# A change to a kernel

A Trainium2 kernel in raw Bass. Each change is traced through the code before it is run; then its result is given, and at the end why.

## The inputs

From the reference program:

~~~python
kernel_name = 'mk_adj_preln_d1_adj_r2_e262c9'
_drawn_inputs = setup_inputs
def setup_inputs(seed: int=0):
    np.random.seed(seed)
    _w = jnp.asarray
    def _rec_inputs():
        import jax
        import jax.numpy as jnp
        _gk = jax.random.key(seed)
        x = -0.0002422 + 1 * jax.random.normal(jax.random.fold_in(_gk, 1), (64, 128, 512), jnp.float32)
        _w = (1.0 + jnp.arange(128, dtype=jnp.float32)) ** (-0.5)
        _w = _w / _w.mean()
        _pij = jnp.clip(0.03125 * _w[:, None] * _w[None, :], 0.0, 1.0)
        _a = jax.random.uniform(jax.random.fold_in(_gk, 2), (64, 128, 128)) < _pij
        adj = _a.astype(jnp.int32)
        return (x, adj)
    x, adj = _rec_inputs()
    def _L0_gnn_setup():
        import jax, jax.numpy as jnp
        import numpy as np
        IN_DIM = 512
        OUT_DIM = 512
        BATCH = 128
        NUM_OBJS = 100
        key = jax.random.key(seed)
        k1, k2, k3, k4, k5 = jax.random.split(key, 5)
        stdv = 1.0 / np.sqrt(OUT_DIM)
        feature = jax.random.normal(k1, (BATCH, NUM_OBJS, IN_DIM), dtype=jnp.float32)
        graph = jax.random.randint(k2, (BATCH, NUM_OBJS, NUM_OBJS), 0, 2, dtype=jnp.int32)
        weight = jax.random.uniform(k3, (IN_DIM, OUT_DIM), dtype=jnp.float32, minval=-stdv, maxval=stdv)
        wq = jax.random.uniform(k4, (IN_DIM, OUT_DIM), dtype=jnp.float32, minval=-stdv, maxval=stdv)
        wk = jax.random.uniform(k5, (IN_DIM, OUT_DIM), dtype=jnp.float32, minval=-stdv, maxval=stdv)
        return {'feature': feature, 'graph': graph, 'weight': weight, 'wq': wq, 'wk': wk}
    _L0_gnn_all = _L0_gnn_setup()
    _L0_gnn_in = {k: v for k, v in _L0_gnn_all.items() if k in ('weight', 'wq', 'wk')}
    del _L0_gnn_all
    return {'x': x, 'adj': adj, 'L0_gnn_weight': _L0_gnn_in['weight'], 'L0_gnn_wq': _L0_gnn_in['wq'], 'L0_gnn_wk': _L0_gnn_in['wk']}
def setup_inputs(seed=0):
    import zlib
    import numpy as np
    out = dict(_drawn_inputs(seed))
    spreads = {}
    factors = {}
    for name, (base, spread) in spreads.items():
        noise = np.random.default_rng([zlib.crc32(name.encode()), seed]).standard_normal(out[name].shape)
        drawn = base * np.exp(spread * noise) if base else spread * noise
        out[name] = jnp.asarray(drawn.astype(out[name].dtype))
    for name, factor in factors.items():
        out[name] = (out[name] * factor).astype(out[name].dtype)
    return out
~~~

## The kernel

This version passes the check below. Parts that the changes do not touch are left out, as marked.

~~~python
import concourse.bass as bass
from concourse import mybir
from contextlib import ExitStack
def graph_attention_kernel(nc, x, adj, weight, wq, wk, out):
    F32, F16, BF16, I32 = mybir.dt.float32, mybir.dt.float16, mybir.dt.bfloat16, mybir.dt.int32
    ALU = mybir.AluOpType
    ACT = mybir.ActivationFunctionType
    AX = mybir.AxisListType
    B, N, D = x.shape
    K = D // N
    GB = 4
    G = B // GB
    HG, HD, HK = GB // 2, D // 2, K // 2
    UNROLL = 4
    LAST = G - 1
    FIRST = 2
    LOOPED = FIRST + 1
    TURNS = (LAST - 2 - LOOPED) // UNROLL
    REST = range(LOOPED + TURNS * UNROLL, LAST)
    SCALE_STEPS = 7
    W_SHIFT = 12
    WARM = 7
    EPS = 1e-5
    H_SCALE = 2.0 ** 10
    W_TOP = 2.0 ** 13
    T_SCALE = 2.0 ** 15 / (H_SCALE * D * W_TOP)
    P_SCALE = 2.0 ** 14
    EXP_MASK = 0x7F800000
    INV_BITS = float(0x7F000000)
    assert N == 128 and D == 512 and B % GB == 0 and TURNS > 1 and len(REST) >= 2 and LAST % 2
    def later(g):
        return not (isinstance(g, int) and g == 0)
    S1, S2, S3, S4 = range(4)
    T1, T2, T3, T4 = range(4)
    N_P1, N_P5, N_P2, N_P6, N_P7, N_P3, N_P4 = range(1, 8)
    OPERANDS = {N_P1: ((0, 0), (0, 0)), N_P2: ((0, 1), (1, 0)), N_P3: (S4, (1, 1)), N_P4: ((1, 1), T4),
                N_P5: (S1, T1), N_P6: (S2, T2), N_P7: (S3, T3)}
    def made(g, n):
        return 7 * g + (n - 7 * FIRST)
    def made_v(g, n):
        if isinstance(g, int) and g == LAST and n in (N_P2, N_P6):
            n = N_P2 + N_P6 - n
        return made(g, n)
    def done(g, n):
        return 2 * g + (n - 2 * FIRST)
    def sums(g, n):
        return 4 * g + (n - 4 * FIRST)
    def whole(g, n):
        return 4 * g + n
    x_dram = x.rearrange("b n d -> n b d")
    adj_dram = adj.rearrange("b n m -> n b m")
    out_dram = out.rearrange("b n d -> n b d")
    ctx = ExitStack()
    with ctx:
        def sb(name, shape, dt):
            return ctx.enter_context(nc.sbuf_tensor(name, shape, dt))
        def pb(name, shape, dt):
            return ctx.enter_context(nc.psum_tensor(name, shape, dt))
        def sem(name):
            return ctx.enter_context(nc.semaphore(name))
        x_sb = sb("x_sb", [N, UNROLL, GB, D], F32)
# ... lines 62 to 72 left out
        v_hi = sb("v_hi", [N, GB, D], F16)
        v_lo = sb("v_lo", [N, GB, D], F16)
        spare = sb("spare", [N, 4, HG, HD], F32)
        last_out, last_p32 = s32[:, 0].rearrange("p a b -> p (a b)"), s32[:, 1].rearrange("p a (b n) -> p (a b) n", n=N)
        p5_t, p5_v, c22_t, c22_v = (spare[:, k].rearrange("p a b -> p (a b)") for k in range(4))
# ... lines 78 to 89 left out
        wqT = hT_hi[:, 1].rearrange("p a k n -> p (a k n)").bitcast(F32).rearrange("p (k r n) -> p k r n", k=K, r=K)
# ... lines 91 to 105 left out
        out_unscale = sb("out_unscale", [N, 1], F32)
# ... lines 107 to 124 left out
        p_hi = sb("p_hi", [N, GB, N], F16)
        p_lo = sb("p_lo", [N, GB, N], F16)
        bank = [pb(f"bank{k}", [N, D], F32) for k in range(7)]
        s_bank = pb("s_bank", [N, GB, N], F32)
        s_flat = s_bank[:].rearrange("p b n -> p (b n)")
        TA, TB, TE, VA, VB, VE, FREE = range(7)
        M_BANK = [bank[k][:] for k in range(K)]
        def t_bank(g):
            return [bank[k][:] for k in (TB, TE, FREE, TA)] if g == 1 else M_BANK
        def v_bank(g):
            return [bank[k][:] for k in ((TB, TE, TA, FREE) if g == 1 else (VB, VE, FREE, TA))]
        def out_bank(g):
            if isinstance(g, int) and g == 0:
                return [bank[VB][:], bank[VE][:], bank[VA][:], s_flat]
            if isinstance(g, int) and g == LAST:
                return [bank[TB][:], bank[TE][:], bank[TA][:], bank[FREE][:]]
            return [bank[FREE][:], s_flat, bank[TA][:], bank[FREE][:]]
        last_half = [bank[FREE][:, :HD], s_flat[:, :HD]]
        wT_bank = [bank[k][:].rearrange("p (k n) -> p k n", k=K) for k in (VB, VE, VA, TE)]
# ... lines 144 to 147 left out
        stored = [sem(f"stored{s}") for s in range(UNROLL)]
# ... lines 149 to 165 left out
        wqT_filled = sem("wqT_filled")
        wkT_copied = sem("wkT_copied")
        wqT_copied = sem("wqT_copied")
# ... lines 169 to 178 left out
        v_filled = sem("v_filled")
# ... lines 180 to 184 left out
        v_hi_made = sem("v_hi_made")
        t_split = sem("t_split")
        v_split = sem("v_split")
        out_filled = sem("out_filled")
        out_read = sem("out_read")
        out_scaled = sem("out_scaled")
        last_added = sem("last_added")
# ... lines 192 to 214 left out
        p_hi_made = sem("p_hi_made")
        p_split = sem("p_split")
        def turn(i, j):
            return i * (UNROLL // 2) + (j + 1) // 2
        def sum_turn(i, j):
            return i * (UNROLL // 2) + j // 2
        block = ctx.enter_context(nc.Block())
        @block.sync
        def _(sp):
            def load_x(g):
                sp.dma_start(x_sb[:, g % UNROLL], x_dram[:, g * GB:(g + 1) * GB, :]).then_inc(x_loaded[g % UNROLL], 16)
            def load_adj(g):
                sp.dma_start(adj_sb[:, g % 2], adj_dram[:, g * GB:(g + 1) * GB, :]).then_inc(adj_loaded[g % 2], 16)
            def transpose_mask(g):
                s = g % 2
                sp.wait_ge(mask_made, g + 1)
                if g >= 2:
                    sp.wait_ge(scores_read, g - 1)
                sp.dma_start_transpose(maskT[:, s], mask[:, s].rearrange("p b m -> p (b m)")).then_inc(maskT_landed[s], 16)
            def transpose_first(b, n, landed):
                sp.wait_ge(h_hi_made, b + n)
                sp.dma_start_transpose(hT_hi[:, 0, b:b + n].rearrange("p b k n -> p (b k) n"),
                                       hn_hi[:, 0, b:b + n].rearrange("p b d -> p (b d)")).then_inc(landed, 16)
                sp.wait_ge(h_split, b + n)
                sp.dma_start_transpose(hT_lo[:, 0, b:b + n].rearrange("p b k n -> p (b k) n"),
                                       hn_lo[:, 0, b:b + n].rearrange("p b d -> p (b d)")).then_inc(landed, 16)
            def transpose_part(dst, src, s, f, landed):
                sp.dma_start_transpose(dst[:, s, f:f + GB].rearrange("p b k n -> p (b k) n"),
                                       src[:, s, f:f + GB].rearrange("p b d -> p (b d)")).then_inc(landed[s], 16)
            def transpose_h(g):
                if g >= 2:
                    sp.wait_ge(scores_filled, g - 1)
                sp.wait_ge(h_hi_made, GB * (g + 1))
                transpose_part(hT_hi, hn_hi, g % 2, 0, hT_landed)
                sp.wait_ge(h_split, GB * (g + 1))
                transpose_part(hT_lo, hn_lo, g % 2, 0, hT_landed)
            def transpose_sums(g):
                sp.wait_ge(s_hi_made, sums(g, 4))
                transpose_part(hT_hi, hn_hi, g % 2, GB, sT_landed)
                sp.wait_ge(s_split, sums(g, 4))
                transpose_part(hT_lo, hn_lo, g % 2, GB, sT_landed)
            def store(g):
                for b in range(GB):
                    sp.wait_ge(out_read, GB * g + b + 1)
                    sp.dma_start(out_dram[:, g * GB + b:g * GB + b + 1, :],
                                 x_sb[:, g % UNROLL, b:b + 1]).then_inc(stored[g % UNROLL], 16)
            def period(g):
                if g + 1 < G:
                    transpose_h(g + 1)
                    transpose_sums(g + 1)
                store(g - 1)
                if g + 3 < G:
                    sp.wait_ge(stored[(g - 1) % UNROLL], 16 * GB * ((g - 1) // UNROLL + 1))
                    load_x(g + 3)
                if g + 1 < G:
                    transpose_mask(g + 1)
                if g + 3 < G:
                    load_adj(g + 3)
            for r in (0, 2):
                sp.dma_start(wk_sb[:, r], wk[r * N:(r + 1) * N, :]).then_inc(wk_loaded[r], 16)
            for r in range(K):
                sp.dma_start(wq_sb[:, r], wq[r * N:(r + 1) * N, :]).then_inc(wq_loaded[r], 16)
            for b in (0, HG):
                sp.dma_start(x_sb[:, 0, b:b + HG], x_dram[:, b:b + HG, :]).then_inc(x0_loaded[b // HG], 16)
            for k in (0, HK):
                sp.dma_start(w_sb[:, k:k + HK], weight.rearrange("(k p) d -> p k d", p=N)[:, k:k + HK]).then_inc(w_loaded[k // HK], 16)
            load_adj(0)
            load_x(1)
# ... lines 283 to 288 left out
            transpose_mask(0)
            load_adj(2)
            transpose_mask(1)
            load_adj(3)
            sp.wait_ge(mt_summed, 4)
            load_x(3)
            for g in range(1, G):
                period(g)
            for n, b in enumerate((0, 2)):
                sp.wait_ge(out_read, GB * LAST + n + 1)
                sp.dma_start(out_dram[:, GB * LAST + b:GB * LAST + b + 1, :],
                             x_sb[:, LAST % UNROLL, b:b + 1]).then_inc(stored[LAST % UNROLL], 16)
            sp.wait_ge(out_read, B)
            sp.dma_start(out_dram[:, B - 1, HD:], x_sb[:, LAST % UNROLL, GB - 1, HD:]).then_inc(stored[LAST % UNROLL], 16)
            for s in range(UNROLL):
                sp.wait_ge(stored[s], 16 * (B // UNROLL + (s == LAST % UNROLL)))
        @block.gpsimd
        def _(pool):
            nc.gpsimd.memset(ident[:], 0.0).then_inc(ident_zeroed, 1)
            nc.gpsimd.memset(eps[:], EPS).then_inc(consts_made, 1)
            nc.gpsimd.memset(minus_one[:], -1.0).then_inc(consts_made, 1)
            nc.gpsimd.memset(minus_half[:], -0.5).then_inc(consts_made, 1)
            nc.gpsimd.memset(h_scale[:], H_SCALE).then_inc(consts_made, 1)
            nc.gpsimd.memset(ones[:], 1.0).then_inc(consts_made, 1)
            pool.wait_ge(ident_zeroed, 1)
            nc.gpsimd.affine_select(out=ident[:], in_=ident[:], compare_op=ALU.not_equal, fill=1.0, base=0,
                                    pattern=[[-1, N]], channel_multiplier=1).then_inc(ident_made, 1)
            def first_scales(f):
                c = slice(HG * f, HG * (f + 1))
                pool.wait_ge(meanvar_made, HG * (f + 1))
                nc.gpsimd.tensor_tensor(var_eps[:, c], mean_var[:, c, 1], eps[:, c], ALU.add).then_inc(ln_step, 1)
                nc.gpsimd.tensor_tensor(neg_mean[:, c], mean_var[:, c, 0], minus_one[:, c], ALU.mult).then_inc(ln_step, 1)
                pool.wait_ge(ln_step, 4 * f + 2)
                nc.gpsimd.tensor_tensor(inv_std[:, c], var_eps[:, c], minus_half[:, c], ALU.pow).then_inc(ln_step, 1)
                pool.wait_ge(ln_step, 4 * f + 3)
                nc.gpsimd.tensor_tensor(rstd[:, c], inv_std[:, c], h_scale[:, c], ALU.mult).then_inc(ln_step, 1)
                pool.wait_ge(ln_step, 4 * f + 4)
                nc.gpsimd.tensor_tensor(shift[:, c], neg_mean[:, c], rstd[:, c], ALU.mult).then_inc(rstd_made, 1)
            def layernorm_scales(g):
                pool.wait_ge(meanvar_made, GB * g + GB)
                pool.wait_ge(h_made, GB * g)
                nc.gpsimd.tensor_tensor(var_eps[:], mean_var[:, :, 1], eps[:], ALU.add).then_inc(ln_step, 1)
                nc.gpsimd.tensor_tensor(neg_mean[:], mean_var[:, :, 0], minus_one[:], ALU.mult).then_inc(ln_step, 1)
                pool.wait_ge(ln_step, 4 * g + 6)
                nc.gpsimd.tensor_tensor(inv_std[:], var_eps[:], minus_half[:], ALU.pow).then_inc(ln_step, 1)
                pool.wait_ge(ln_step, 4 * g + 7)
                nc.gpsimd.tensor_tensor(rstd[:], inv_std[:], h_scale[:], ALU.mult).then_inc(ln_step, 1)
                pool.wait_ge(ln_step, 4 * g + 8)
                nc.gpsimd.tensor_tensor(shift[:], neg_mean[:], rstd[:], ALU.mult).then_inc(rstd_made, 1)
            def lo_of_h(g, s, b):
                pool.wait_ge(h_hi_made, GB * g + b + 1)
                nc.gpsimd.tensor_tensor(hn_lo[:, s, b], h[:, b], hn_hi[:, s, b], ALU.subtract).then_inc(h_split, 1)
            def quadrant(p, q):
                return h[:, HG * p:HG * (p + 1), HD * q:HD * (q + 1)]
            def sum_s1(g):
                pool.wait_ge(h_made, GB * g + GB)
                nc.gpsimd.tensor_tensor(s32[:, S1], quadrant(1, 0), quadrant(1, 1), ALU.add).then_inc(s_made, 1)
            def sum_s3(g):
                nc.gpsimd.tensor_tensor(s32[:, S3], quadrant(0, 0), quadrant(1, 0), ALU.subtract).then_inc(s_made, 1)
            def sum_s2(g):
                pool.wait_ge(s_made, sums(g, 1))
                nc.gpsimd.tensor_tensor(s32[:, S2], s32[:, S1], quadrant(0, 0), ALU.subtract).then_inc(s_made, 1)
            def sum_s4(g):
                pool.wait_ge(s_made, sums(g, 3))
                nc.gpsimd.tensor_tensor(s32[:, S4], quadrant(0, 1), s32[:, S2], ALU.subtract).then_inc(s_made, 1)
            def lo_of_sum(g, s, n, f):
                pool.wait_ge(s_hi_made, sums(g, n + 1))
                low = hn_lo[:, s, GB + f].rearrange("p (b d) -> p b d", b=HG)
                high = hn_hi[:, s, GB + f].rearrange("p (b d) -> p b d", b=HG)
                nc.gpsimd.tensor_tensor(low, s32[:, f], high, ALU.subtract).then_inc(s_split, 1)
            def sums_of_h(g, s):
                lo_of_h(g, s, 0)
                lo_of_h(g, s, 1)
                sum_s1(g)
                sum_s3(g)
                lo_of_h(g, s, 2)
                lo_of_h(g, s, 3)
                sum_s2(g)
                sum_s4(g)
            def lows_of_sums(g, s):
                for n, f in enumerate((S1, S3, S2, S4)):
                    lo_of_sum(g, s, n, f)
            def period(g, j):
                layernorm_scales(g + 2)
                sums_of_h(g + 2, j % 2)
                lows_of_sums(g + 2, j % 2)
# ... lines 375 to 391 left out
            nc.gpsimd.tensor_tensor(mt32[:, T3], m32[:, HK:, HD:], m32[:, 0:HK, HD:], ALU.subtract).then_inc(mt_summed, 1)
            pool.wait_ge(mt_summed, 1)
            nc.gpsimd.tensor_tensor(mt32[:, T2], m32[:, HK:, HD:], mt32[:, T1], ALU.subtract).then_inc(mt_summed, 1)
            layernorm_scales(2)
            pool.wait_ge(mt_summed, 3)
            nc.gpsimd.tensor_tensor(mt32[:, T4], m32[:, HK:, :HD], mt32[:, T2], ALU.subtract).then_inc(mt_summed, 1)
            lo_of_h(2, 0, 0)
            lo_of_h(2, 0, 1)
# ... lines 400 to 409 left out
            period(FIRST, FIRST)
            with pool.Fori(0, TURNS) as i:
                for j in range(LOOPED, LOOPED + UNROLL):
                    period(i * UNROLL + j, j)
            for g in REST:
                if g + 2 < G:
                    period(g, g)
            pool.wait_ge(inv_made, G)
            nc.gpsimd.tensor_tensor(last_p32, exps[:], row_inv[:].unsqueeze(2).to_broadcast([N, GB, N]),
                                    ALU.mult).then_inc(last_p, 1)
            pool.wait_ge(out_filled, GB * LAST)
            pool.wait_ge(last_p, 1)
            for b in (0, HG):
                pool.wait_ge(p_hi_made, GB * LAST + b + HG)
                nc.gpsimd.tensor_tensor(p_lo[:, b:b + HG], last_p32[:, b:b + HG], p_hi[:, b:b + HG],
                                        ALU.subtract).then_inc(p_split, HG)
            pool.wait_ge(out_scaled, 1)
            o = x_sb[:, LAST % UNROLL, 1]
            nc.gpsimd.tensor_tensor(o, o, last_out, ALU.add).then_inc(last_added, 1)
        @block.scalar
        def _(act):
            for r in (1, 3):
                act.dma_start(wk_sb[:, r], wk[r * N:(r + 1) * N, :]).then_inc(wk_loaded[r], 16)
            def normalise_h(g, s, b):
                act.wait_ge(rstd_made, 1 if isinstance(g, int) and g == 0 and b < HG else g + 2)
                if isinstance(g, int) and g <= FIRST:
                    if g > 0:
                        act.wait_ge(h_split, GB * (g - 1) + b + 1)
                else:
                    act.wait_ge(s_made, sums(g, 0))
                nc.scalar.activation(h[:, b], x_sb[:, s, b], ACT.Relu, bias=shift[:, b:b + 1],
                                     scale=rstd[:, b:b + 1]).then_inc(h_made, 1)
            def hi_of_h(g, s, b, turns=0, sum_turns=0):
                act.wait_ge(h_made, GB * g + b + 1)
                if b == 0 and not (isinstance(turns, int) and turns == 0):
                    act.wait_ge(hT_landed[s], 2 * 16 * turns)
                if b == 0 and not (isinstance(sum_turns, int) and sum_turns == 0):
                    act.wait_ge(sT_landed[s], 2 * 16 * sum_turns)
                nc.scalar.activation(hn_hi[:, s, b], h[:, b], ACT.Copy).then_inc(h_hi_made, 1)
            def hi_of_sum(g, s, n, f):
                act.wait_ge(s_made, sums(g, n + 1))
                nc.scalar.activation(hn_hi[:, s, GB + f].rearrange("p (b d) -> p b d", b=HG), s32[:, f],
                                     ACT.Copy).then_inc(s_hi_made, 1)
            def t_quadrant(p, q):
                return tT_hi[:, HK * q:HK * (q + 1), HG * p:HG * (p + 1), :]
            def v_quadrant(p, q):
                return v_hi[:, HG * p:HG * (p + 1), HD * q:HD * (q + 1)]
            def t_view(src):
                return src.rearrange("p (c b n) -> p c b n", c=HK, b=HG)
            def v_view(src):
                return src.rearrange("p (b d) -> p b d", b=HG)
            def copy_p1_t(g):
                act.wait_ge(t_filled, made(g, N_P1))
                act.wait_ge(t_split, 4 * g)
                if isinstance(g, int) and g == FIRST:
                    act.wait_ge(v_split, GB + 1)
                nc.scalar.activation(bank[TB][:], bank[TA][:], ACT.Copy).then_inc(t_copied, 1)
            def copy_p5_t(g):
                act.wait_ge(t_filled, made(g, N_P5))
                nc.scalar.activation(p5_t, bank[TE][:], ACT.Copy).then_inc(t_copied, 1)
            def copy_p1_v(g):
                act.wait_ge(v_filled, made_v(g, N_P1))
                act.wait_ge(v_split, 4 * g)
                nc.scalar.activation(bank[VB][:], bank[VA][:], ACT.Copy).then_inc(v_copied, 1)
            def copy_p5_v(g):
                act.wait_ge(v_filled, made_v(g, N_P5))
                nc.scalar.activation(p5_v, bank[VE][:], ACT.Copy).then_inc(v_copied, 1)
            def hi_of_t11(g):
                act.wait_ge(scores_filled, g)
                act.wait_ge(t_filled, made(g, N_P2))
                nc.scalar.activation(t_quadrant(0, 0), t_view(bank[TA][:]), ACT.Copy, scale=T_SCALE).then_inc(t_hi, 1)
            def hi_of_t22(g):
                act.wait_ge(t_summed, done(g, 2))
                nc.scalar.activation(t_quadrant(1, 1), t_view(c22_t), ACT.Copy, scale=T_SCALE).then_inc(t_hi, 1)
            def hi_of_t12(g):
                act.wait_ge(t_filled, made(g, N_P3))
                nc.scalar.activation(t_quadrant(0, 1), t_view(bank[TE][:]), ACT.Copy, scale=T_SCALE).then_inc(t_hi, 1)
            def hi_of_t21(g):
                act.wait_ge(t_filled, made(g, N_P4))
                nc.scalar.activation(t_quadrant(1, 0), t_view(bank[TB][:]), ACT.Copy, scale=T_SCALE).then_inc(t_hi, 1)
            def hi_of_v11(g):
                act.wait_ge(out_filled, GB * g)
                act.wait_ge(v_filled, made_v(g, N_P2))
                nc.scalar.activation(v_quadrant(0, 0), v_view(bank[VA][:]), ACT.Copy, scale=T_SCALE).then_inc(v_hi_made, 1)
            def hi_of_v22(g):
                act.wait_ge(v_summed, done(g, 2))
                nc.scalar.activation(v_quadrant(1, 1), v_view(c22_v), ACT.Copy, scale=T_SCALE).then_inc(v_hi_made, 1)
            def hi_of_v12(g):
                act.wait_ge(v_filled, made_v(g, N_P3))
                nc.scalar.activation(v_quadrant(0, 1), v_view(bank[VE][:]), ACT.Copy, scale=T_SCALE).then_inc(v_hi_made, 1)
            def hi_of_v21(g):
                act.wait_ge(v_filled, made_v(g, N_P4))
                nc.scalar.activation(v_quadrant(1, 0), v_view(bank[VB][:]), ACT.Copy, scale=T_SCALE).then_inc(v_hi_made, 1)
            def exponentials(g):
                act.wait_ge(shift_made, g + 1)
                if later(g):
                    act.wait_ge(p_split, GB * g)
                    act.wait_ge(sum_scaled, g)
                for b in range(GB):
                    nc.scalar.activation(exps[:, b], alpha[:, b], ACT.Exp, bias=shift_max[:, b:b + 1], scale=s_unscale[:],
                                         accum_out=row_sum[:, b:b + 1]).then_inc(exp_made, 1)
            def hi_of_whole_v(g, b):
                act.wait_ge(whole_v, whole(g, b + 1))
                if later(g):
                    act.wait_ge(out_filled, GB * g)
                nc.scalar.activation(v_hi[:, b], v_bank(g)[b], ACT.Copy, scale=T_SCALE).then_inc(v_hi_made, 1)
            def hi_of_whole_t(g, c):
                act.wait_ge(whole_t, whole(g, c + 1))
                if later(g):
                    act.wait_ge(scores_filled, g)
                nc.scalar.activation(tT_hi[:, c], t_bank(g)[c].rearrange("p (b n) -> p b n", b=GB), ACT.Copy,
                                     scale=T_SCALE).then_inc(t_hi, 1)
            def hi_of_p(g, graphs=range(GB)):
                act.wait_ge(inv_made, g + 1)
                if later(g):
                    act.wait_ge(out_filled, GB * g)
                for b in graphs:
                    nc.scalar.activation(p_hi[:, b], exps[:, b], ACT.Copy, scale=row_inv[:, b:b + 1]).then_inc(p_hi_made, 1)
# ... lines 528 to 530 left out
                def hi_of_h2(b):
                    hi_of_h(g + 2, j % 2, b, turn(i, j), sum_turn(i, j))
# ... lines 533 to 558 left out
                    hi_of_sum(g + 2, j % 2, 1, S3)
                hi_of_t21(g)
                hi_of_v22(g)
                hi_of_v12(g)
                if nxt2:
                    hi_of_sum(g + 2, j % 2, 2, S2)
                hi_of_v21(g)
                if nxt2:
                    hi_of_sum(g + 2, j % 2, 3, S4)
            for r in range(K):
                act.wait_ge(wkT_filled, r + 1)
                nc.scalar.activation(wkT[:, :, r], wT_bank[r], ACT.Copy).then_inc(wkT_copied, 1)
            for r in range(K):
                act.wait_ge(wqT_filled, r + 1)
                nc.scalar.activation(wqT[:, :, r], wT_bank[r % 2], ACT.Copy).then_inc(wqT_copied, 1)
            for b in range(GB):
                normalise_h(0, 0, b)
                if b > 0:
                    hi_of_h(0, 0, b - 1)
            hi_of_h(0, 0, GB - 1)
            def copy_m(k):
                act.wait_ge(m_split, k + 1)
                nc.scalar.activation(m32[:, k], M_BANK[k], ACT.Copy, scale=m_scale[:]).then_inc(m_copied, 1)
            act.wait_ge(scale_step, 3)
            for k in range(K):
                nc.scalar.activation(w_hi[:, k], w_sb[:, k], ACT.Copy, scale=w_scale[:]).then_inc(w_hi_made, 1)
            act.wait_ge(scale_step, 5)
            for k in range(K):
                act.wait_ge(m_filled, k + 1)
                nc.scalar.activation(m_hi[:, k], M_BANK[k], ACT.Copy, scale=m_scale[:]).then_inc(m_hi_made, 1)
            for k in range(K - 1):
                copy_m(k)
# ... lines 591 to 654 left out
            exponentials(LAST - 1)
            copy_p5_t(LAST)
            copy_p1_v(LAST)
            hi_of_p(LAST - 1)
            hi_of_t11(LAST)
            copy_p5_v(LAST)
            hi_of_t22(LAST)
            hi_of_t12(LAST)
            hi_of_t21(LAST)
            exponentials(LAST)
            hi_of_v11(LAST)
            hi_of_p(LAST, range(HG + 1))
            hi_of_v12(LAST)
            hi_of_v22(LAST)
            hi_of_p(LAST, range(HG + 1, GB))
            hi_of_v21(LAST)
            act.wait_ge(s_split, sums(LAST, 4))
            act.wait_ge(out_filled, GB * LAST + 2)
            nc.scalar.activation(last_out, out_bank(LAST)[1], ACT.Copy, scale=out_unscale[:]).then_inc(out_scaled, 1)
            act.wait_ge(out_read, B - 1)
            act.dma_start(out_dram[:, B - 1, :HD], x_sb[:, LAST % UNROLL, GB - 1, :HD]).then_inc(stored[LAST % UNROLL], 16)
            act.wait_ge(last_added, 1)
            act.dma_start(out_dram[:, GB * LAST + 1:GB * LAST + 2, :],
                          x_sb[:, LAST % UNROLL, 1:2]).then_inc(stored[LAST % UNROLL], 16)
        @block.vector
        def _(vec):
            def stats(g, s, loads, b):
                if b == 0:
                    vec.wait_ge(x_loaded[s], 16 * (loads - (s == 0)))
                    if later(g):
                        vec.wait_ge(rstd_made, g + 1)
                nc.vector.bn_stats(raw_stats[:, b], x_sb[:, s, b]).then_inc(stats_taken, 1)
            def mean_variance(g, b):
                nc.vector.bn_aggr(mean_var[:, b], raw_stats[:, b]).then_inc(meanvar_made, 1)
            def t_quadrant(dst, p, q):
                return dst[:, HK * q:HK * (q + 1), HG * p:HG * (p + 1), :]
            def v_quadrant(dst, p, q):
                return dst[:, HG * p:HG * (p + 1), HD * q:HD * (q + 1)]
            def lo_of_t(g, n, src, p, q):
                vec.wait_ge(t_hi, 4 * g + n + 1)
                nc.vector.scalar_tensor_tensor(t_quadrant(tT_lo, p, q), src.rearrange("p (c b n) -> p c b n", c=HK, b=HG),
                                               T_SCALE, t_quadrant(tT_hi, p, q), ALU.mult, ALU.subtract).then_inc(t_split, 1)
            def lo_of_v(g, n, src, p, q):
                vec.wait_ge(v_hi_made, 4 * g + n + 1)
                nc.vector.scalar_tensor_tensor(v_quadrant(v_lo, p, q), src.rearrange("p (b d) -> p b d", b=HG),
                                               T_SCALE, v_quadrant(v_hi, p, q), ALU.mult, ALU.subtract).then_inc(v_split, 1)
            def sum_x_t(g):
                vec.wait_ge(t_filled, made(g, N_P6))
                vec.wait_ge(t_copied, done(g, 2))
                nc.vector.tensor_tensor(bank[TE][:], bank[TB][:], p5_t, ALU.add).then_inc(t_summed, 1)
            def sum_c22_t(g):
                vec.wait_ge(t_filled, made(g, N_P7))
                nc.vector.tensor_tensor(c22_t, bank[TB][:], p5_t, ALU.add).then_inc(t_summed, 1)
            def sum_x_v(g):
                vec.wait_ge(v_filled, made_v(g, N_P6))
                vec.wait_ge(v_copied, done(g, 2))
                nc.vector.tensor_tensor(bank[VE][:], bank[VB][:], p5_v, ALU.add).then_inc(v_summed, 1)
            def sum_c22_v(g):
                vec.wait_ge(v_filled, made_v(g, N_P7))
                nc.vector.tensor_tensor(c22_v, bank[VB][:], p5_v, ALU.add).then_inc(v_summed, 1)
            def make_mask(g, s, loads):
                vec.wait_ge(adj_loaded[s], 16 * loads)
                if not isinstance(g, int) or g > 1:
                    vec.wait_ge(maskT_landed[s], 16 * (loads - 1))
                nc.vector.tensor_scalar(mask[:, s], adj_sb[:, s], 0.0, None, ALU.not_equal).then_inc(mask_made, 1)
            def softmax_shift(g, s, loads):
                vec.wait_ge(scores_filled, g + 1)
                vec.wait_ge(maskT_landed[s], 16 * loads)
                if later(g):
                    vec.wait_ge(exp_made, GB * g)
                nc.vector.scalar_tensor_tensor(alpha[:], s_bank[:], 0.0, maskT[:, s], ALU.max,
                                               ALU.mult).then_inc(scores_read, 1)
                vec.wait_ge(scores_read, g + 1)
                nc.vector.tensor_reduce(row_max[:], alpha[:], AX.X, ALU.max).then_inc(max_found, 1)
                vec.wait_ge(max_found, g + 1)
                nc.vector.tensor_scalar(shift_max[:], row_max[:], s_unscale[:], -1.0, ALU.mult,
                                        ALU.mult).then_inc(shift_made, 1)
            def softmax_sum(g):
                vec.wait_ge(exp_made, GB * g + GB)
                nc.vector.tensor_scalar(row_sum_s[:], row_sum[:], 1.0 / P_SCALE, None,
                                        ALU.mult).then_inc(sum_scaled, 1)
                vec.wait_ge(sum_scaled, g + 1)
                if later(g):
                    vec.wait_ge(p_hi_made, GB * g)
                nc.vector.reciprocal(row_inv[:], row_sum_s[:]).then_inc(inv_made, 1)
            def lo_of_p(g):
                for b in range(GB):
                    vec.wait_ge(p_hi_made, GB * g + b + 1)
                    nc.vector.scalar_tensor_tensor(p_lo[:, b], exps[:, b], row_inv[:, b:b + 1], p_hi[:, b], ALU.mult,
                                                   ALU.subtract).then_inc(p_split, 1)
            def residual(g, s, b):
                vec.wait_ge(out_filled, GB * g + b + 1)
                nc.vector.scalar_tensor_tensor(x_sb[:, s, b], out_bank(g)[b], out_unscale[:], x_sb[:, s, b],
                                               ALU.mult, ALU.add).then_inc(out_read, 1)
            def period(i, j, nxt=True, nxt2=True):
                g = i * UNROLL + j
                def stats2(b):
                    stats(g + 2, (j + 2) % UNROLL, i + (j + 2) // UNROLL + 1, b)
# ... lines 753 to 756 left out
                softmax_sum(g - 1)
                if nxt2:
                    stats2(2)
                    stats2(3)
                    vec.wait_ge(stats_taken, GB * (g + 2) + GB)
                if nxt:
                    make_mask(g + 1, (j + 1) % 2, i * (UNROLL // 2) + (j + 1) // 2 + 1)
                if nxt2:
                    for b in range(GB):
                        mean_variance(g + 2, b)
                lo_of_p(g - 1)
                lo_of_t(g, 0, bank[TA][:], 0, 0)
                sum_x_t(g)
                sum_x_v(g)
                for b in range(GB):
                    residual(g - 1, (j - 1) % UNROLL, b)
                sum_c22_t(g)
                lo_of_v(g, 0, bank[VA][:], 0, 0)
                sum_c22_v(g)
                lo_of_t(g, 1, c22_t, 1, 1)
                lo_of_t(g, 2, bank[TE][:], 0, 1)
                lo_of_t(g, 3, bank[TB][:], 1, 0)
                lo_of_v(g, 1, c22_v, 1, 1)
                lo_of_v(g, 2, bank[VE][:], 0, 1)
                lo_of_v(g, 3, bank[VB][:], 1, 0)
            def lo_of_whole_v(g, b):
                vec.wait_ge(v_hi_made, GB * g + b + 1)
                nc.vector.scalar_tensor_tensor(v_lo[:, b], v_bank(g)[b], T_SCALE, v_hi[:, b], ALU.mult,
                                               ALU.subtract).then_inc(v_split, 1)
            def lo_of_whole_t(g, c):
                vec.wait_ge(t_hi, K * g + c + 1)
                nc.vector.scalar_tensor_tensor(tT_lo[:, c], t_bank(g)[c].rearrange("p (b n) -> p b n", b=GB), T_SCALE,
                                               tT_hi[:, c], ALU.mult, ALU.subtract).then_inc(t_split, 1)
            def stats_first(b):
                if b % HG == 0:
                    vec.wait_ge(x0_loaded[b // HG], 16)
                nc.vector.bn_stats(raw_stats[:, b], x_sb[:, 0, b]).then_inc(stats_taken, 1)
                vec.wait_ge(stats_taken, b + 1)
                mean_variance(0, b)
            def stats_all(g, s, b):
                stats(g, s, 1, b)
                vec.wait_ge(stats_taken, GB * g + b + 1)
                mean_variance(g, b)
            def lo_of_wt(f):
                vec.wait_ge(wt_hi_made, f + 1)
                nc.vector.scalar_tensor_tensor(wt_lo[:, f], wt32[:, f], w_scale[:], wt_hi[:, f], ALU.mult,
                                               ALU.subtract).then_inc(wt_split, 1)
            def lo_of_mt(f):
                vec.wait_ge(mt_hi_made, f + 1)
                nc.vector.tensor_tensor(mt_lo[:, f], mt32[:, f], mt_hi[:, f], ALU.subtract).then_inc(mt_split, 1)
            def weight_max(w, dst):
                nc.vector.tensor_reduce(dst, w, AX.X, ALU.max, apply_absolute_value=True).then_inc(w_maxed, 1)
# ... lines 809 to 907 left out
            lo_of_t(LAST, 1, c22_t, 1, 1)
            lo_of_t(LAST, 2, bank[TE][:], 0, 1)
            for b in range(HG):
                residual(LAST - 1, (LAST - 1) % UNROLL, b)
            lo_of_t(LAST, 3, bank[TB][:], 1, 0)
            for b in range(HG, GB):
                residual(LAST - 1, (LAST - 1) % UNROLL, b)
            softmax_shift(LAST, LAST % 2, LAST // 2 + 1)
            sum_x_v(LAST)
            softmax_sum(LAST)
            sum_c22_v(LAST)
            lo_of_v(LAST, 0, bank[VA][:], 0, 0)
            lo_of_v(LAST, 1, bank[VE][:], 0, 1)
            lo_of_v(LAST, 2, c22_v, 1, 1)
            lo_of_v(LAST, 3, bank[VB][:], 1, 0)
            for b in (0, 2):
                residual(LAST, LAST % UNROLL, b)
            for f in range(2):
                vec.wait_ge(out_filled, B + f)
                o = x_sb[:, LAST % UNROLL, GB - 1, HD * f:HD * (f + 1)]
                nc.vector.scalar_tensor_tensor(o, last_half[f], out_unscale[:], o,
                                               ALU.mult, ALU.add).then_inc(out_read, 1)
        @block.tensor
        def _(pe):
            def left(part, s, a):
                if isinstance(a, tuple):
                    return part[:, s, HG * a[0]:HG * (a[0] + 1), HK * a[1]:HK * (a[1] + 1)]
                return part[:, s, GB + a].rearrange("p (b k) n -> p b k n", b=HG)
            def right(part, sums, b):
                if isinstance(b, tuple):
                    return part[:, HK * b[0]:HK * (b[0] + 1), HD * b[1]:HD * (b[1] + 1)]
                return sums[:, b]
# ... lines 940 to 953 left out
            def product_v(s, n, dst, first):
                a, b = OPERANDS[n]
                ah, al = left(hT_hi, s, a), left(hT_lo, s, a)
                bh, bl = right(w_hi, wt_hi, b), right(w_lo, wt_lo, b)
                for r in range(HG):
                    o = dst[:, r * HD:(r + 1) * HD]
                    for k in range(HK):
                        nc.tensor.matmul(o, ah[:, r, k], bh[:, k], start=first and r == 0 and k == 0, stop=False,
                                         skip_group_check=True)
                        nc.tensor.matmul(o, ah[:, r, k], bl[:, k], start=False, stop=False, skip_group_check=True)
                        last = nc.tensor.matmul(o, al[:, r, k], bh[:, k], start=False, stop=k == HK - 1,
                                                skip_group_check=True)
                last.then_inc(v_filled, 1)
            def scores(g, s, quadrants=True):
                for b in range(GB):
                    if b % HG == 0:
                        pe.wait_ge(t_split, 4 * g + (3 if quadrants and b == 0 else 4))
                    o = s_bank[:, b]
                    for k in range(K):
                        nc.tensor.matmul(o, hT_hi[:, s, b, k], tT_hi[:, k, b], start=k == 0, stop=False)
                        nc.tensor.matmul(o, hT_hi[:, s, b, k], tT_lo[:, k, b], start=False, stop=False)
                        last = nc.tensor.matmul(o, hT_lo[:, s, b, k], tT_hi[:, k, b], start=False, stop=k == K - 1)
                last.then_inc(scores_filled, 1)
            def product_out(g, b):
                dst = out_bank(g)[b]
                nc.tensor.matmul(dst, p_hi[:, b], v_hi[:, b], start=True, stop=False)
                nc.tensor.matmul(dst, p_hi[:, b], v_lo[:, b], start=False, stop=False)
                nc.tensor.matmul(dst, p_lo[:, b], v_hi[:, b], start=False, stop=True).then_inc(out_filled, 1)
            def outs(g):
                pe.wait_ge(p_split, GB * g + GB)
                product_out(g, 0)
                pe.wait_ge(scores_read, g + 1)
                product_out(g, 1)
                pe.wait_ge(t_split, 4 * g + 5)
                product_out(g, 2)
                pe.wait_ge(out_read, GB * g + 1)
                product_out(g, 3)
            def first_use(g, split, f):
                if g == FIRST:
                    pe.wait_ge(split, f + 1)
            def period(i, j):
                g = i * UNROLL + j
                s = j % 2
                pe.wait_ge(hT_landed[s], 2 * 16 * turn(i, j))
                if g == FIRST:
                    pe.wait_ge(v_split, GB + HG + 1)
                product_t(s, N_P1, bank[TA][:], True)
                pe.wait_ge(sT_landed[s], 2 * 16 * sum_turn(i, j))
                if g == FIRST:
                    pe.wait_ge(v_split, GB + HG)
                first_use(g, mt_split, T1)
                product_t(s, N_P5, bank[TE][:], True)
                pe.wait_ge(v_split, 4 * g)
                product_v(s, N_P1, bank[VA][:], True)
                first_use(g, wt_split, T1)
# ... lines 1009 to 1032 left out
                pe.wait_ge(out_read, GB * g - 2)
                scores(g, s)
            def transpose_wk(r):
                pe.wait_ge(wk_loaded[r], 16)
                for k in range(K):
                    last = nc.tensor.transpose(wT_bank[r][:, k], wk_sb[:, r, k * N:(k + 1) * N], ident[:])
                last.then_inc(wkT_filled, 1)
            def transpose_wq(r):
                pe.wait_ge(wq_loaded[r], 16)
                if r < 2:
                    pe.wait_ge(wkT_copied, r + 1)
                else:
                    pe.wait_ge(wqT_copied, r - 1)
                for k in range(K):
                    last = nc.tensor.transpose(wT_bank[r % 2][:, k], wq_sb[:, r, k * N:(k + 1) * N], ident[:])
                last.then_inc(wqT_filled, 1)
            def product_m(c, ks=range(K)):
                pe.wait_ge(wkT_copied, K)
                pe.wait_ge(wqT_copied, c + 1)
                for k in ks:
                    last = nc.tensor.matmul(M_BANK[c], wqT[:, k, c], wkT[:, k], start=k == 0,
                                            stop=k == K - 1)
                if k == K - 1:
                    last.then_inc(m_filled, 1)
            def whole_product_v(g, b):
                s, dst = g % 2, v_bank(g)[b]
                for k in range(K):
                    if g == 0 and b == 0:
                        pe.wait_ge(w_split, k + 1)
                    nc.tensor.matmul(dst, hT_hi[:, s, b, k], w_hi[:, k], start=k == 0, stop=False)
                    nc.tensor.matmul(dst, hT_hi[:, s, b, k], w_lo[:, k], start=False, stop=False)
                    last = nc.tensor.matmul(dst, hT_lo[:, s, b, k], w_hi[:, k], start=False, stop=k == K - 1)
                last.then_inc(whole_v, 1)
            def whole_product_t(g, c):
                s, cols = g % 2, slice(c * N, (c + 1) * N)
                for k in range(K):
                    nc.tensor.matmul(t_bank(g)[c], m_hi[:, k, cols], hT_hi[:, s, 0:GB, k], start=k == 0, stop=False)
                    nc.tensor.matmul(t_bank(g)[c], m_hi[:, k, cols], hT_lo[:, s, 0:GB, k], start=False, stop=False)
                    last = nc.tensor.matmul(t_bank(g)[c], m_lo[:, k, cols], hT_hi[:, s, 0:GB, k], start=False,
                                            stop=k == K - 1)
                last.then_inc(whole_t, 1)
# ... lines 1074 to 1125 left out
            product_t(s, N_P5, bank[TE][:], True)
            pe.wait_ge(v_split, GB * LAST)
            product_v(s, N_P1, bank[VA][:], True)
            pe.wait_ge(t_copied, done(LAST, 1))
# ... lines 1130 to 1138 left out
            pe.wait_ge(out_read, GB * LAST - 2)
            scores(LAST, s)
            pe.wait_ge(v_copied, done(LAST, 1))
            product_v(s, N_P6, bank[VB][:], False)
            product_v(s, N_P2, bank[VA][:], False)
            pe.wait_ge(v_summed, done(LAST, 1))
            product_v(s, N_P7, bank[VB][:], False)
            product_v(s, N_P3, bank[VE][:], False)
            pe.wait_ge(v_summed, done(LAST, 2))
            product_v(s, N_P4, bank[VB][:], False)
            pe.wait_ge(out_read, GB * LAST)
            for b in range(GB):
                pe.wait_ge(p_split, GB * LAST + (HG if b < HG else GB))
                pe.wait_ge(v_split, GB * LAST + (2 if b < HG else 4))
                if b < GB - 1:
                    product_out(LAST, b)
            for f in range(2):
                dst, cols = last_half[f], slice(HD * f, HD * (f + 1))
                nc.tensor.matmul(dst, p_hi[:, b], v_hi[:, b, cols], start=True, stop=False)
                nc.tensor.matmul(dst, p_hi[:, b], v_lo[:, b, cols], start=False, stop=False)
                nc.tensor.matmul(dst, p_lo[:, b], v_hi[:, b, cols], start=False, stop=True).then_inc(out_filled, 1)
_INS = ["x", "adj", "L0_gnn_weight", "L0_gnn_wq", "L0_gnn_wk"]
def kernel(**inputs):
    import numpy as _np
    import concourse.bacc as _bacc
    from concourse import mybir as _mybir
# ... lines 1165 to 1167 left out
    for name in _INS:
        a = _np.ascontiguousarray(inputs[name])
        arrays[f"in_{name}"] = a
        args.append(nc.dram_tensor(f"in_{name}", a.shape, _mybir.dt.from_np(a.dtype), kind="ExternalInput").ap())
    shape = inputs["x"].shape
    args.append(nc.dram_tensor("out_h", shape, _mybir.dt.float32, kind="ExternalOutput").ap())
# ... lines 1174 to 1177 left out
~~~

## The check

Each version is built for the chip and then run in the instruction-level simulator with its race detector on. The run must end, and the outputs must be finite and agree with the reference within bounds. A version can fail by a data race, a semaphore race, a deadlock, NaN or inf, wrong values, a read of memory that it has not written, or a refusal by the build. The simulator fills memory that was never written with NaN and refuses most reads of bytes that still belong to an earlier tile.

## Change 1, to the kernel above

~~~diff
--- before.py
+++ after.py
@@ -19,7 +19,7 @@
     REST = range(LOOPED + TURNS * UNROLL, LAST)
     SCALE_STEPS = 7
     W_SHIFT = 12
-    WARM = 7
+    WARM = 6
     EPS = 1e-5
     H_SCALE = 2.0 ** 10
     W_TOP = 2.0 ** 13
@@ -298,6 +298,9 @@
                 sp.wait_ge(out_read, GB * LAST + n + 1)
                 sp.dma_start(out_dram[:, GB * LAST + b:GB * LAST + b + 1, :],
                              x_sb[:, LAST % UNROLL, b:b + 1]).then_inc(stored[LAST % UNROLL], 16)
+            sp.wait_ge(last_added, 2)
+            sp.dma_start(out_dram[:, GB * LAST + 1:GB * LAST + 2, :],
+                         x_sb[:, LAST % UNROLL, 1:2]).then_inc(stored[LAST % UNROLL], 16)
             sp.wait_ge(out_read, B)
             sp.dma_start(out_dram[:, B - 1, HD:], x_sb[:, LAST % UNROLL, GB - 1, HD:]).then_inc(stored[LAST % UNROLL], 16)
             for s in range(UNROLL):
@@ -419,13 +422,14 @@
                                     ALU.mult).then_inc(last_p, 1)
             pool.wait_ge(out_filled, GB * LAST)
             pool.wait_ge(last_p, 1)
-            for b in (0, HG):
-                pool.wait_ge(p_hi_made, GB * LAST + b + HG)
-                nc.gpsimd.tensor_tensor(p_lo[:, b:b + HG], last_p32[:, b:b + HG], p_hi[:, b:b + HG],
-                                        ALU.subtract).then_inc(p_split, HG)
-            pool.wait_ge(out_scaled, 1)
-            o = x_sb[:, LAST % UNROLL, 1]
-            nc.gpsimd.tensor_tensor(o, o, last_out, ALU.add).then_inc(last_added, 1)
+            for c in (slice(0, 2), slice(2, 3), slice(3, 4)):
+                pool.wait_ge(p_hi_made, GB * LAST + c.stop)
+                nc.gpsimd.tensor_tensor(p_lo[:, c], last_p32[:, c], p_hi[:, c],
+                                        ALU.subtract).then_inc(p_split, c.stop - c.start)
+            for f in range(2):
+                pool.wait_ge(out_scaled, f + 1)
+                o = x_sb[:, LAST % UNROLL, 1, HD * f:HD * (f + 1)]
+                nc.gpsimd.tensor_tensor(o, o, last_out[:, HD * f:HD * (f + 1)], ALU.add).then_inc(last_added, 1)
         @block.scalar
         def _(act):
             for r in (1, 3):
@@ -568,7 +572,10 @@
             for r in range(K):
                 act.wait_ge(wkT_filled, r + 1)
                 nc.scalar.activation(wkT[:, :, r], wT_bank[r], ACT.Copy).then_inc(wkT_copied, 1)
-            for r in range(K):
+            act.wait_ge(wqT_filled, 1)
+            for k in (0, HK):
+                nc.scalar.activation(wqT[:, k:k + HK, 0], wT_bank[0][:, k:k + HK], ACT.Copy).then_inc(wqT_copied, 1)
+            for r in range(1, K):
                 act.wait_ge(wqT_filled, r + 1)
                 nc.scalar.activation(wqT[:, :, r], wT_bank[r % 2], ACT.Copy).then_inc(wqT_copied, 1)
             for b in range(GB):
@@ -670,12 +677,12 @@
             hi_of_v21(LAST)
             act.wait_ge(s_split, sums(LAST, 4))
             act.wait_ge(out_filled, GB * LAST + 2)
-            nc.scalar.activation(last_out, out_bank(LAST)[1], ACT.Copy, scale=out_unscale[:]).then_inc(out_scaled, 1)
+            for f in range(2):
+                cols = slice(HD * f, HD * (f + 1))
+                nc.scalar.activation(last_out[:, cols], out_bank(LAST)[1][:, cols], ACT.Copy,
+                                     scale=out_unscale[:]).then_inc(out_scaled, 1)
             act.wait_ge(out_read, B - 1)
             act.dma_start(out_dram[:, B - 1, :HD], x_sb[:, LAST % UNROLL, GB - 1, :HD]).then_inc(stored[LAST % UNROLL], 16)
-            act.wait_ge(last_added, 1)
-            act.dma_start(out_dram[:, GB * LAST + 1:GB * LAST + 2, :],
-                          x_sb[:, LAST % UNROLL, 1:2]).then_inc(stored[LAST % UNROLL], 16)
         @block.vector
         def _(vec):
             def stats(g, s, loads, b):
@@ -766,9 +773,15 @@
                         mean_variance(g + 2, b)
                 lo_of_p(g - 1)
                 lo_of_t(g, 0, bank[TA][:], 0, 0)
-                sum_x_t(g)
-                sum_x_v(g)
-                for b in range(GB):
+                if isinstance(g, int) and g == FIRST:
+                    residual(g - 1, (j - 1) % UNROLL, 0)
+                    sum_x_t(g)
+                    sum_x_v(g)
+                else:
+                    sum_x_t(g)
+                    sum_x_v(g)
+                    residual(g - 1, (j - 1) % UNROLL, 0)
+                for b in range(1, GB):
                     residual(g - 1, (j - 1) % UNROLL, b)
                 sum_c22_t(g)
                 lo_of_v(g, 0, bank[VA][:], 0, 0)
@@ -917,9 +930,15 @@
             softmax_sum(LAST)
             sum_c22_v(LAST)
             lo_of_v(LAST, 0, bank[VA][:], 0, 0)
-            lo_of_v(LAST, 1, bank[VE][:], 0, 1)
+            for r in range(HG):
+                vec.wait_ge(v_hi_made, 4 * LAST + 2)
+                nc.vector.scalar_tensor_tensor(v_lo[:, r, HD:], bank[VE][:, r * HD:(r + 1) * HD], T_SCALE,
+                                               v_hi[:, r, HD:], ALU.mult, ALU.subtract).then_inc(v_split, 1)
             lo_of_v(LAST, 2, c22_v, 1, 1)
-            lo_of_v(LAST, 3, bank[VB][:], 1, 0)
+            for r in range(HG):
+                vec.wait_ge(v_hi_made, 4 * LAST + 4)
+                nc.vector.scalar_tensor_tensor(v_lo[:, HG + r, :HD], bank[VB][:, r * HD:(r + 1) * HD], T_SCALE,
+                                               v_hi[:, HG + r, :HD], ALU.mult, ALU.subtract).then_inc(v_split, 1)
             for b in (0, 2):
                 residual(LAST, LAST % UNROLL, b)
             for f in range(2):
@@ -980,12 +999,15 @@
                 nc.tensor.matmul(dst, p_hi[:, b], v_lo[:, b], start=False, stop=False)
                 nc.tensor.matmul(dst, p_lo[:, b], v_hi[:, b], start=False, stop=True).then_inc(out_filled, 1)
             def outs(g):
-                pe.wait_ge(p_split, GB * g + GB)
+                pe.wait_ge(p_split, GB * g + 1)
                 product_out(g, 0)
+                pe.wait_ge(p_split, GB * g + 2)
                 pe.wait_ge(scores_read, g + 1)
                 product_out(g, 1)
+                pe.wait_ge(p_split, GB * g + 3)
                 pe.wait_ge(t_split, 4 * g + 5)
                 product_out(g, 2)
+                pe.wait_ge(p_split, GB * g + 4)
                 pe.wait_ge(out_read, GB * g + 1)
                 product_out(g, 3)
             def first_use(g, split, f):
@@ -1042,14 +1064,15 @@
                 if r < 2:
                     pe.wait_ge(wkT_copied, r + 1)
                 else:
-                    pe.wait_ge(wqT_copied, r - 1)
+                    pe.wait_ge(wqT_copied, r)
                 for k in range(K):
                     last = nc.tensor.transpose(wT_bank[r % 2][:, k], wq_sb[:, r, k * N:(k + 1) * N], ident[:])
                 last.then_inc(wqT_filled, 1)
             def product_m(c, ks=range(K)):
                 pe.wait_ge(wkT_copied, K)
-                pe.wait_ge(wqT_copied, c + 1)
                 for k in ks:
+                    if c > 0 or k % HK == 0:
+                        pe.wait_ge(wqT_copied, c + 2 if c > 0 else k // HK + 1)
                     last = nc.tensor.matmul(M_BANK[c], wqT[:, k, c], wkT[:, k], start=k == 0,
                                             stop=k == K - 1)
                 if k == K - 1:
@@ -1148,8 +1171,8 @@
             product_v(s, N_P4, bank[VB][:], False)
             pe.wait_ge(out_read, GB * LAST)
             for b in range(GB):
-                pe.wait_ge(p_split, GB * LAST + (HG if b < HG else GB))
-                pe.wait_ge(v_split, GB * LAST + (2 if b < HG else 4))
+                pe.wait_ge(p_split, GB * LAST + max(b + 1, HG))
+                pe.wait_ge(v_split, GB * LAST + (2, 3, 5, 6)[b])
                 if b < GB - 1:
                     product_out(LAST, b)
             for f in range(2):
~~~

### Trace

1. The hunks, in order.
 - `WARM = 7` becomes 6. Its use is not printed.
 - SP: a new store of graph 1 of LAST after `last_added >= 2`.
 - Pool: `p_lo` at LAST in three slices; the final add in two column halves; `out_scaled` and `last_added` now reach 2.
 - ACT: the first `wqT` copy in two halves, so `wqT_copied` reaches 5.
 - ACT: `last_out` in halves; its store of graph 1 is removed.
 - DVE `period`: at FIRST, `residual(g-1, ..., 0)` goes before `sum_x_t`.
 - DVE at LAST: VE and VB lows split by row, so `v_split` gets 6 there.
 - PE `outs`: `p_split` waited per graph.
 - PE: `transpose_wq` and `product_m` waits renumbered.
 - PE at LAST: `p_split` and `v_split` waits renumbered.

2. `wqT`. ACT increments: r=0 halves give 1 and 2; r=1, 2, 3 give 3, 4, 5. `transpose_wq(2)` overwrites `wT_bank[0]` (VB) after `wqT_copied >= 2`, so both halves are read. `transpose_wq(3)` overwrites VE after 3, which is r=1. `product_m(0)` waits 1 before k=0 and 2 before k=2; the halves cover k=0,1 and k=2,3 of `wqT[:, k, 0]`. For c=1, 2, 3 the waits are 3, 4, 5. Shapes are [128, 2, 128] on both sides. ACT incrementing while PE waits on a lower threshold is monotonic with one incrementer.
 Could a caller pass `ks` so that c=0 skips a wait? The calls are in omitted lines, but k=2 always carries its own wait, and k=0 must run first because it holds `start`. Could another hidden line wait on `wqT_copied`? The printed lines do not show one.

3. `p_lo` at LAST. LAST is 15, so the base is 60. `hi_of_p(LAST, range(3))` makes `p_hi_made` 61, 62, 63, and the later call 64. Pool waits 62, 63, 64, and increments `p_split` to 62, 63, 64. PE waits 62, 62, 63, 64 for b=0..3. Each graph's slice is therefore written before its matmul. Is the increment unordered against DVE's increments for group 14? Pool first waits `out_filled >= 60`, which follows all of DVE's lows for group 14 through PE's wait of GB*g+4. The same wait keeps `p_lo` from being overwritten early.

4. `v_split` at LAST. DVE order: lo 0 (rows 0,1, left) 61; VE r=0 62; VE r=1 63; c22 (rows 2,3, right) 64; VB r=0 65; VB r=1 66. PE waits 62, 63, 65, 66. Row 0 needs left and right: 62. Row 1: 63. Row 2: right at 64, left at 65. Row 3: 66. The high parts: the lows wait `v_hi_made` 62 for v12 and 64 for v21, and ACT issues v11, v12, v22, v21, in agreement. The operands `bank[VE][:, r*HD:(r+1)*HD]` and `v_lo[:, r, HD:]` are both [128, 256], with one PSUM input.
 Could PE now enter a bank that DVE still reads? The outputs go to TB, TE, TA, FREE and `s_flat`; the remaining lows read VE, VB or SBUF. `scores(LAST)` was already gated on the t lows, and `out_read >= 60` stands before the loop. No bank is shared.

5. The tail. ACT waits `out_filled >= 62`, then reads TE in two halves while PE may write TA, FREE or `s_flat`, which are other banks. Pool waits `out_scaled` 1 and 2, adding disjoint 256-column halves of `x_sb[:, 3, 1]`. SP stores all 512 columns after `last_added >= 2`, after both halves. Could SP block others? After this point SP waits `out_read >= 64`, stores, and makes its final waits on `stored`; nothing behind `last_added` needs SP. ACT's half-store waits only `out_read >= 63`. The stores of LAST are b=0, b=2, b=1 and two halves: five, so `stored[3]` ends at 16*17, matching the final wait. The removed ACT wait on `last_added` guarded only the store removed with it.

6. `outs(g)` with finer waits. Graph b reads `p_hi[:, b]` and `p_lo[:, b]`; `lo_of_p` increments once per graph in order, and each low follows its high by `p_hi_made`. Did the old early wait of GB*g+4 also cover something else? Product 0 writes FREE, last read by `residual(g-1, 3)`. In the steady state that residual is issued in DVE's preceding period, and PE's `v_split >= 4*(g+1)` (in the next period, before these products if `outs` sits after product P1 of v) is met by lows that DVE issues after it. The same wait covers `v_lo` of group g. Product 1 still waits `scores_read`, product 2 `t_split`, product 3 `out_read`. For groups 0 and 1 the surrounding waits are in omitted lines: `outs(0)` would write VB, which held v of group 0, so its cover is not visible. A read of `v_lo` needs a v wait there in any case, which could only be hidden by the old fourth low if DVE interleaved the two; this stays open.

7. DVE at FIRST. `residual(1, 1, 0)` waits `out_filled >= 5` before `sum_x_t(2)`. Can PE give `product_out(1, 0)` without `t_summed` for group 2? Product 2 of `outs(1)` waits `t_split >= 9`, from `lo_of_t(2, 0)`, which stands ahead of the residual. Product 0 waits `p_split >= 5`, from `lo_of_p(1)`, also ahead.
 In the earlier order, product 3 waited for residual 0, which stood behind `sum_x_v` and its wait for P6 of v; so P6 of t and of v precede product 3 on PE. If a `t_summed` wait (for P7 into TB) stands before `outs`, the new order is a cycle; if `outs` comes first, it is open. The place of `outs` lies in omitted lines of the PE period. DVE issuing all four residuals before `sum_c22_t`, which needs P7, agrees with `outs` before P7 but does not prove it.
 Data: `sum_x_t` writes TE and residual 0 reads FREE and `x_sb`, so the exchange moves no shared bytes. The residual order 0, 1, 2, 3 and its `out_read` counts are unchanged; for other g the issue order is as before.

8. `WARM`. The name is used only in omitted lines. The printed lines show no dependence of a count on it.

9. Weighing. Every renumbered semaphore agrees with its producers, and every split covers its bytes. The riskiest change is the residual at FIRST, a possible deadlock whose deciding PE lines are not printed; the printed DVE order leans towards safety. Next is `outs` for group 0. For the finer reads at LAST, `(2, 3, 5, 6)[b]` closes the access. The forecast is a pass, with deadlock as the chief alternative.

Verdict before the run: it passes the check (chance of passing: 77 in 100).

### Result

The version passed the check. It also gave the right result on a Trainium2 chip.

## Why change 1 passed

A near version failed with a data race:

~~~text
PsumBankConflict: PSUM bank conflict (core 0): DVE READ(bank5) and the earlier Activation READ(bank5) both use PSUM bank 5, partitions 0-31, and nothing orders them: the earlier instruction is Activation instruction #525 and engine DVE is only synchronized with Activation instructions through #524.
Prior Instruction I-2019 : ACT Activation out=[dt.float16@v_hi_set+768:[[2048, 128], [1, 256]]] in=[dt.float32@bank5_set+256:[[512, 128], [1, 256]], 0, 0.00000762939453125, 0] func=ActivationFunctionType.Copy  update:S[v_hi_made]++1
[cut]
~~~

From that version to this one:

~~~diff
--- before.py
+++ after.py
@@ -672,15 +672,8 @@
             hi_of_v11(LAST)
             hi_of_p(LAST, range(HG + 1))
-            act.wait_ge(v_filled, made_v(LAST, N_P3))
-            for r in range(HG):
-                nc.scalar.activation(v_hi[:, r, HD:], bank[VE][:, r * HD:(r + 1) * HD], ACT.Copy,
-                                     scale=T_SCALE).then_inc(v_hi_made, 1)
+            hi_of_v12(LAST)
             hi_of_v22(LAST)
-            act.wait_ge(v_filled, made_v(LAST, N_P4))
-            for r in range(HG):
-                nc.scalar.activation(v_hi[:, HG + r, :HD], bank[VB][:, r * HD:(r + 1) * HD], ACT.Copy,
-                                     scale=T_SCALE).then_inc(v_hi_made, 1)
-                if r == 0:
-                    hi_of_p(LAST, range(HG + 1, GB))
+            hi_of_p(LAST, range(HG + 1, GB))
+            hi_of_v21(LAST)
             act.wait_ge(s_split, sums(LAST, 4))
             act.wait_ge(out_filled, GB * LAST + 2)
@@ -939,10 +932,10 @@
             lo_of_v(LAST, 0, bank[VA][:], 0, 0)
             for r in range(HG):
-                vec.wait_ge(v_hi_made, 4 * LAST + 2 + r)
+                vec.wait_ge(v_hi_made, 4 * LAST + 2)
                 nc.vector.scalar_tensor_tensor(v_lo[:, r, HD:], bank[VE][:, r * HD:(r + 1) * HD], T_SCALE,
                                                v_hi[:, r, HD:], ALU.mult, ALU.subtract).then_inc(v_split, 1)
-            lo_of_v(LAST, 3, c22_v, 1, 1)
+            lo_of_v(LAST, 2, c22_v, 1, 1)
             for r in range(HG):
-                vec.wait_ge(v_hi_made, 4 * LAST + 5 + r)
+                vec.wait_ge(v_hi_made, 4 * LAST + 4)
                 nc.vector.scalar_tensor_tensor(v_lo[:, HG + r, :HD], bank[VB][:, r * HD:(r + 1) * HD], T_SCALE,
                                                v_hi[:, HG + r, :HD], ALU.mult, ALU.subtract).then_inc(v_split, 1)
~~~

Likely the easiest break is at LAST, where DVE now makes its `v_lo` pieces of VE and VB row by row. ACT and DVE both read those banks, and the deciding rule is the Trainium skill's PSUM rule: two engines on one bank and quadrant collide, even read against read on disjoint columns.

Here `hi_of_v12(LAST)` copies both rows of VE in one ACT instruction and raises `v_hi_made` once, to 62. DVE waits `4 * LAST + 2` = 62 before either row, so ACT has finished with bank 5. For VB, `hi_of_v21` raises it to 64 and DVE waits 64.

The near version split ACT's copy too, so 62 meant row 0 only. Its DVE wait `4 * LAST + 2 + r` let row 0's low start while ACT read row 1 from the same bank. The message shows that copy: `v_hi_set+768` is row 1's right half (512 + 256), read from `bank5_set+256`; DVE was synchronised only through #524, likely the row 0 copy. The message gives no DVE id; the row 0 low is likely. The near version's VB rows had the same shape with `4 * LAST + 5 + r`; the message, cut as printed, does not show whether they collide too.

The trace in hindsight. Step 4 carried the relevant fact, the lows wait `v_hi_made` 62 and 64, but used it for the data only. Its bank question was "Could PE now enter a bank that DVE still reads?"; ACT reading VE or VB beside DVE was not asked, so the closest danger was closed without being named.

Step 9 ranked the residual at FIRST as riskiest. Steps 6 and 7 left that order and `outs` for group 0 open on left-out lines, and step 8 left `WARM`; the pass settles these for this build and run. Step 2's absence of other `wqT_copied` waits also rested on unseen lines.

To carry over. When a PSUM reader is split into pieces by columns, check that each piece is ordered against the other engine's whole read of that bank and quadrant, and not merely against its read of the columns the piece needs.
